# DLRM tower: three-layer feature interaction over embeddings, then a top MLP

A Trainium2 kernel in raw Bass, and a series of changes to it. Each change is traced through the code, then its result is given.

GPSIMD gathers embedding rows by indirect DMA, first into `E_0`, then a quarter of a group at a time into `E_q`; PE transposes them into `psP` and DVE copies them to `xp` and forms the pairwise products `PX`. Sixteen steps of 16 tiles follow. In each, PE computes `psT` from `H_bd` and `PX`, ACT copies it to `T_sb`, PE accumulates 78 segments into `psG` for `G2_sb`, and DVE's `keep` fills `kept`, which SP sends to `kept_out`. Meanwhile `next_h` prepares the next step's `H_bd` through `PT`, `psH` and `H_sb`, and after the last step PE contracts the kept sums with the weights and runs the top layers. The five engine streams are ordered only by explicit semaphores, with thresholds that grow with the step number.

## The inputs

The reference program's inputs, by name, type and shape:

~~~text
dense_ctx: float32 [512, 16]
ids: int32 [512, 32]
tbl_0: float32 [12500, 64]
tbl_1: float32 [125000, 64]
tbl_2: float32 [1000, 64]
tbl_3: float32 [12500, 64]
tbl_4: float32 [125000, 64]
tbl_5: float32 [1250, 64]
tbl_6: float32 [12500, 64]
tbl_7: float32 [1250, 64]
tbl_8: float32 [12500, 64]
tbl_9: float32 [125000, 64]
tbl_10: float32 [1250, 64]
tbl_11: float32 [1000, 64]
tbl_12: float32 [1000, 64]
tbl_13: float32 [1000, 64]
tbl_14: float32 [12500, 64]
tbl_15: float32 [1000, 64]
tbl_16: float32 [1250, 64]
tbl_17: float32 [1250, 64]
tbl_18: float32 [12500, 64]
tbl_19: float32 [1250, 64]
tbl_20: float32 [12500, 64]
tbl_21: float32 [1000, 64]
tbl_22: float32 [1250, 64]
tbl_23: float32 [1250, 64]
tbl_24: float32 [12500, 64]
tbl_25: float32 [1000, 64]
tbl_26: float32 [1000, 64]
tbl_27: float32 [1000, 64]
tbl_28: float32 [1250, 64]
tbl_29: float32 [1000, 64]
tbl_30: float32 [1000, 64]
tbl_31: float32 [1000, 64]
W_top1: float32 [272, 512]
b_top1: float32 [512]
W_top2: float32 [512, 256]
b_top2: float32 [256]
W_top3: float32 [256, 1]
L0_rec_W0: float32 [128, 1024]
L0_rec_b0: float32 [128]
L0_rec_W1: float32 [128, 2048]
L0_rec_b1: float32 [128]
L0_rec_W2: float32 [128, 2048]
L0_rec_b2: float32 [128]
~~~

## The kernel

This version passes the check below.

~~~python
from contextlib import ExitStack
import concourse.bass as bass
from concourse import mybir
FP32 = mybir.dt.float32
INT32 = mybir.dt.int32
ALU = mybir.AluOpType
ACT = mybir.ActivationFunctionType
B, NF, K = 512, 32, 64
C = 64
P = 128
DENSE = 16
GROUPS = B // P
TILES = 16
STEPS = B // 2 // TILES
QUARTERS = 4
FQ = NF // QUARTERS
PAIRS = NF * (NF + 1) // 2
COLS = PAIRS + NF
HALFCOLS = COLS // 2
CHUNKS = [(c, min(P, PAIRS - c)) for c in range(0, PAIRS, P)]
NCH = len(CHUNKS)
LOT = 4
BANK = 512
G1COLS, G0COLS = TILES * NF, 2 * (TILES // 4) * NF
KEEP = G1COLS + G0COLS
SLOTS = 4
FIRST_LOOKUPS = STEPS - QUARTERS
def pair_at(z):
    return 32 * z if z < 16 else 33 * (31 - z) + 1
def g2_segments():
    out = []
    for z in range(NF):
        low = min(z, 16)
        if low:
            out.append((z, pair_at(0) + z, 32, 0, low))
        if z > 16:
            out.append((z, pair_at(16) + z, -33, 16, z - 16))
        out.append((z, pair_at(z) + z, 1, z, NF - z))
    return out
def dlrm_tower(nc, dense_ctx, ids, tables, W_top1, b_top1, W_top2, b_top2, W_top3,
               W0, b0, W1, b1, W2, b2, y_out):
    ctx = ExitStack()
    with ctx:
        def sb(name, shape, dt=FP32):
            return ctx.enter_context(nc.sbuf_tensor(name, shape, dt))
        def ps(name, shape):
            return ctx.enter_context(nc.psum_tensor(name, shape, FP32))
        def sem(name):
            return ctx.enter_context(nc.semaphore(name))
        XCOLS, PCOLS = GROUPS * NF * K, TILES * COLS
        xp = sb("xp", [P, XCOLS + PCOLS])
        XT = xp[:, 0:XCOLS].rearrange("p (g z s) -> p g z s", g=GROUPS, z=NF)
        PX = xp[:, XCOLS:XCOLS + PCOLS].rearrange("p (t c) -> p t c", t=TILES)
        T_flat = sb("T_sb", [P, TILES * COLS])
        T_sb = T_flat[:, :].rearrange("p (t c) -> p t c", t=TILES)
        PT = sb("PT", [P, SLOTS, BANK])
        E_q = sb("E_q", [P, FQ, K])
        H_sb = sb("H_sb", [P, 2, BANK])
        H_bd = sb("H_bd", [P, TILES, P])
        W1_bd = sb("W1_bd", [P, NF, P])
        b1_bd = sb("b1_bd", [P, P])
        W0T = sb("W0T", [P, NCH, C])
        G2_flat = sb("G2_sb", [P, NF * B // 2])
        G2_sb = G2_flat[:, :].rearrange("p (y s) -> p y s", y=NF)
        kept = sb("kept", [P, KEEP])
        ident = sb("ident", [P, P])
        ids_0 = sb("ids_0", [P, NF], INT32)
        ids_g = sb("ids_g", [P, NF], INT32)
        Wt1 = sb("Wt1", [P, 2, 512])
        Wt1d = sb("Wt1d", [DENSE, 512])
        Wt2 = sb("Wt2", [P, 4, 256])
        Wt3 = sb("Wt3", [P, 2])
        dT = sb("dT", [DENSE, B])
        b0_col = sb("b0_col", [P, 1])
        zb = sb("zb", [P, 2])
        zb64 = sb("zb64", [P, 2])
        bt1 = sb("bt1", [P, 4])
        bt2 = sb("bt2", [P, 2])
        raw = XCOLS
        W0_raw = xp[:, raw:raw + 1024].rearrange("p (i z) -> p i z", z=NF)
        W1_raw = xp[:, raw + 1024:raw + 3072].rearrange("p (i z) -> p i z", z=NF)
        W2_raw = xp[:, raw + 3072:raw + 5120].rearrange("p (i z) -> p i z", z=NF)
        W0_sym = xp[0:C, raw + 5120:raw + 5120 + PAIRS]
        d_raw = xp[:, raw + 5888:raw + 5888 + GROUPS * DENSE].rearrange("p (g d) -> p g d", g=GROUPS)
        E_0 = G2_flat[:, 0:NF * K].rearrange("p (z k) -> p z k", z=NF)
        W2T_new = T_flat[:, 0:4096].rearrange("p (y o) -> p y o", y=NF)
        W0z_new = T_flat[:, 4096:6144].rearrange("p (y o) -> p y o", y=NF)
        W1h_new = T_flat[:, 6144:8192].rearrange("p (z o) -> p z o", z=NF)
        W2T = xp[:, 0:4096].rearrange("p (y o) -> p y o", y=NF)
        G01 = xp[:, 4096:4096 + STEPS * KEEP].rearrange("p (n c) -> p n c", n=STEPS)
        G1_all = G01[:, :, 0:G1COLS].rearrange("p n (z t) -> p n z t", z=NF)
        G0_all = G01[:, :, G1COLS:KEEP].rearrange("p n (h y q) -> p n h y q", h=2, y=NF)
        W0z = PT[:, :, :].rearrange("p a b -> p (a b)").rearrange("p (y o) -> p y o", y=NF)
        W1h = H_bd[:, :, :].rearrange("p a b -> p (a b)").rearrange("p (z o) -> p z o", z=NF)
        zA = T_flat[:, 0:512]
        zB = T_flat[:, 512:1024]
        h1 = T_flat[:, 1024:3072].rearrange("p (m b) -> p m b", m=4)
        h2 = T_flat[:, 3072:4096].rearrange("p (m b) -> p m b", m=2)
        y_sb = T_flat[0:1, 4096:4608]
        weights_out = nc.dram_tensor("weights_out", [P, 8192], FP32, kind="Internal").ap()
        kept_out = nc.dram_tensor("kept_out", [STEPS, P, KEEP], FP32, kind="Internal").ap()
        psT = ps("psT", [P, 4, BANK])
        psP = ps("psP", [P, 2, BANK])
        psH = ps("psH", [P, BANK])
        psG = ps("psG", [P, BANK])
        small_in = sem("small_in")
        w0_in, w1_in, w2_in = sem("w0_in"), sem("w1_in"), sem("w2_in")
        ids0_in, idsg_in = sem("ids0_in"), sem("idsg_in")
        zeroed = sem("zeroed")
        w0_sym = sem("w0_sym")
        zb_ready = sem("zb_ready")
        w_tr = sem("w_tr")
        w_evac = sem("w_evac")
        w_spilled = sem("w_spilled")
        first_rows = [sem(f"first_rows{q}") for q in range(QUARTERS)]
        rows_in = sem("rows_in")
        lookups_begun = sem("lookups_begun")
        x_tr = sem("x_tr")
        x_evac = sem("x_evac")
        px_ready = sem("px_ready")
        p_tr = sem("p_tr")
        p_evac = sem("p_evac")
        p_used = sem("p_used")
        h_evac = sem("h_evac")
        h_tr = sem("h_tr")
        hbd_ready = sem("hbd_ready")
        t_ready = sem("t_ready")
        t_evac = sem("t_evac")
        g0_ready = sem("g0_ready")
        g0_evac = sem("g0_evac")
        g1_kept = sem("g1_kept")
        kept_sent = sem("kept_sent")
        g2_ready = sem("g2_ready")
        g2_evac = sem("g2_evac")
        w2t_in, w0z_in, w1h_in, g01_in = sem("w2t_in"), sem("w0z_in"), sem("w1h_in"), sem("g01_in")
        z0_ready, z1_ready, z2_ready = sem("z0_ready"), sem("z1_ready"), sem("z2_ready")
        z_evac = sem("z_evac")
        h1_ready, h1_evac = sem("h1_ready"), sem("h1_evac")
        h2_ready, h2_evac = sem("h2_ready"), sem("h2_evac")
        y_ready, y_evac, y_sent = sem("y_ready"), sem("y_evac"), sem("y_sent")
        LOTS = 2 * 2 * NCH
        N_ZERO = 3
        W_BANKS = NF // 4 + NF // 8 + NF // 4 + 2
        SMALL = 13
        block = ctx.enter_context(nc.Block())
        @block.sync
        def _(sp):
            sp.dma_start(ids_0[:, :], ids[0:P, :]).then_inc(ids0_in, 16)
            sp.dma_start(W0_raw.rearrange("p i z -> p (i z)"), W0).then_inc(w0_in, 16)
            sp.dma_start(W1_raw.rearrange("p i z -> p (i z)"), W1).then_inc(w1_in, 16)
            sp.dma_start(W2_raw.rearrange("p i z -> p (i z)"), W2).then_inc(w2_in, 16)
            sp.dma_start(d_raw, dense_ctx.rearrange("(g p) d -> p g d", p=P)).then_inc(w2_in, 16)
            sp.dma_start(Wt1[:, :, :], W_top1[0:2 * P, :].rearrange("(a p) n -> p a n", p=P)).then_inc(small_in, 16)
            sp.dma_start(Wt1d[:, :], W_top1[2 * P:2 * P + DENSE, :]).then_inc(small_in, 16)
            sp.dma_start(Wt2[:, :, :], W_top2.rearrange("(a p) n -> p a n", p=P)).then_inc(small_in, 16)
            sp.dma_start(Wt3[:, :], W_top3.rearrange("(a p) o -> p (a o)", p=P),
                         allow_slow_non_contiguous=True).then_inc(small_in, 16)
            sp.dma_start(bt1[:, :], b_top1.rearrange("(m p) -> p m", p=P),
                         allow_slow_non_contiguous=True).then_inc(small_in, 16)
            sp.dma_start(bt2[:, :], b_top2.rearrange("(m p) -> p m", p=P),
                         allow_slow_non_contiguous=True).then_inc(small_in, 16)
            for lot in range(2):
                sp.dma_start(b0_col[C * lot:C * lot + C, :], b0[0:C].unsqueeze(1)).then_inc(small_in, 16)
            sp.dma_start(zb[0:C, 0:1], b0[C:P].unsqueeze(1)).then_inc(small_in, 16)
            sp.dma_start(zb[C:P, 0:1], b1[C:P].unsqueeze(1)).then_inc(small_in, 16)
            sp.dma_start(zb[:, 1:2], b2.unsqueeze(1)).then_inc(small_in, 16)
            sp.wait_ge(zeroed, N_ZERO)
            for h in range(2):
                sp.dma_start(b1_bd[C * h:C * h + C, C * h:C * h + C],
                             b1[0:C].unsqueeze(0).broadcast_to([C, C])).then_inc(small_in, 16)
            sp.wait_ge(w_evac, W_BANKS)
            sp.dma_start(weights_out, T_flat[:, 0:8192]).then_inc(w_spilled, 16)
            with sp.Fori(0, STEPS) as n:
                sp.wait_ge(g1_kept, n + 1)
                sp.wait_ge(g0_evac, n + 1)
                sp.dma_start(kept_out[bass.ds(n, 1), :, :].rearrange("a p c -> (a p) c"), kept[:, :])\
                  .then_inc(kept_sent, 16)
            sp.wait_ge(w_spilled, 16)
            sp.wait_ge(p_used, LOTS // 2 * STEPS)
            sp.dma_start(W0z.rearrange("p y o -> p (y o)"), weights_out[:, 4096:6144]).then_inc(w0z_in, 16)
            sp.wait_ge(px_ready, STEPS)
            sp.dma_start(W2T.rearrange("p y o -> p (y o)"), weights_out[:, 0:4096]).then_inc(w2t_in, 16)
            sp.wait_ge(g0_ready, STEPS)
            sp.dma_start(W1h.rearrange("p z o -> p (z o)"), weights_out[:, 6144:8192]).then_inc(w1h_in, 16)
            sp.wait_ge(kept_sent, 16 * STEPS)
            sp.dma_start(G01, kept_out.rearrange("n p c -> p n c")).then_inc(g01_in, 16)
            sp.wait_ge(y_evac, 1)
            sp.dma_start(y_out.rearrange("(g h s) o -> o h g s", g=GROUPS, h=2),
                         y_sb.rearrange("o (h g s) -> o h g s", h=2, g=GROUPS)).then_inc(y_sent, 16)
            sp.wait_ge(y_sent, 16)
        @block.gpsimd
        def _(pool):
            nc.gpsimd.memset(ident[:, :], 0.0).then_inc(zeroed, 1)
            nc.gpsimd.memset(b1_bd[:, :], 0.0).then_inc(zeroed, 1)
            nc.gpsimd.memset(H_bd[:, :, :], 0.0).then_inc(zeroed, 1)
            pool.wait_ge(zeroed, N_ZERO)
            nc.gpsimd.affine_select(out=ident[:, :], in_=ident[:, :], compare_op=ALU.not_equal, fill=1.0,
                                    base=0, pattern=[[-1, P]], channel_multiplier=1).then_inc(zeroed, 1)
            pool.wait_ge(ids0_in, 16)
            for z in range(NF):
                nc.gpsimd.indirect_dma_start(
                    out=E_0[:, z, :], out_offset=None, in_=tables[z],
                    in_offset=bass.IndirectOffsetOnAxis(ap=ids_0[:, z:z + 1], axis=0),
                ).then_inc(first_rows[z // FQ], 16)
            with pool.Fori(1, GROUPS) as g:
                pool.wait_ge(rows_in, 16 * NF * (g - 1))
                pool.dma_start(ids_g[:, :], ids[bass.ds(g * P, P), :]).then_inc(idsg_in, 16)
                pool.wait_ge(idsg_in, 16 * g)
                for q in range(QUARTERS):
                    pool.wait_ge(x_tr, QUARTERS * g + q)
                    pool.sem_inc(lookups_begun, 1)
                    for z in range(FQ * q, FQ * q + FQ):
                        nc.gpsimd.indirect_dma_start(
                            out=E_q[:, z - FQ * q, :], out_offset=None, in_=tables[z],
                            in_offset=bass.IndirectOffsetOnAxis(ap=ids_g[:, z:z + 1], axis=0),
                        ).then_inc(rows_in, 16)
        @block.tensor
        def _(pe):
            mm = nc.tensor.matmul
            def transposed_to(out, rows, first, eye):
                n = rows.shape[1]
                return mm(out[first:first + n], rows, eye, start=True, stop=True, tile_position=(0, first))
            def x_transposes(rows, bank):
                for a in range(FQ):
                    for h in range(2):
                        last = transposed_to(psP[:, bank, K * a:K * a + K], rows[:, a, :], C * h,
                                             ident[:, C * h:C * h + C])
                last.then_inc(x_tr, 1)
            def lot_transposes(m, pr, c, lot):
                k = (pr * NCH + c) * 2 + lot
                c0, cn = CHUNKS[c]
                if k >= 2:
                    pe.wait_ge(p_evac, LOTS * m + k - 1)
                for a in range(LOT):
                    tile = (2 * pr + lot) * LOT + a
                    last = nc.tensor.transpose(psP[0:cn, k % 2, P * a:P * a + P],
                                               PX[:, tile, c0:c0 + cn], ident[:, :])
                last.then_inc(p_tr, 1)
            def h_matmuls(m, pr, c):
                cn = CHUNKS[c][1]
                k = (pr * NCH + c) * 2
                pe.wait_ge(p_evac, LOTS * m + k + 2)
                for lot in range(2):
                    last = mm(psH[C * lot:C * lot + C, :], W0T[0:cn, c, :], PT[0:cn, (k + lot) % SLOTS, :],
                              start=(c == 0), stop=(c == NCH - 1), tile_position=(0, C * lot))
                last.then_inc(p_used, 1)
            def h_transposes(m, pr):
                pe.wait_ge(h_evac, 2 * m + pr + 1)
                for a in range(LOT):
                    last = nc.tensor.transpose(psT[:, pr, P * a:P * a + P], H_sb[:, pr, P * a:P * a + P],
                                               ident[:, :])
                last.then_inc(h_tr, 1)
            def next_h(m, g2):
                for pr in range(2):
                    for c in range(NCH):
                        for lot in range(2):
                            lot_transposes(m, pr, c, lot)
                        if c == 0 and pr == 1:
                            h_matmuls(m, 0, NCH - 1)
                            g2(2)
                            h_transposes(m, 0)
                        if c == 1 and pr == 1:
                            h_matmuls(m, 1, 0)
                        elif c:
                            h_matmuls(m, pr, c - 1)
                        g2(5)
                h_matmuls(m, 1, NCH - 1)
                g2(3)
                h_transposes(m, 1)
            count = [0]
            def next_bank():
                k = count[0]
                count[0] += 1
                if k >= 4:
                    pe.wait_ge(w_evac, k - 3)
                return psT[:, k % 4, :]
            pe.wait_ge(zeroed, N_ZERO + 1)
            pe.wait_ge(w1_in, 16)
            for z in range(0, NF, 4):
                bank = next_bank()
                for a in range(4):
                    for h in range(2):
                        last = transposed_to(bank[:, P * a:P * a + P], W1_raw[:, 0:C, z + a], C * h, ident[:, :])
                last.then_inc(w_tr, 1)
            pe.wait_ge(w0_in, 16)
            for y in range(0, NF, 8):
                bank = next_bank()
                for a in range(8):
                    for j in range(4):
                        last = transposed_to(bank[:, C * a:C * a + C], W0_raw[:, :, y + a], NF * j, ident[:, C:P])
                last.then_inc(w_tr, 1)
            pe.wait_ge(w2_in, 32)
            for y in range(0, NF, 4):
                bank = next_bank()
                for a in range(4):
                    for h in range(2):
                        last = transposed_to(bank[:, P * a:P * a + P], W2_raw[:, 0:C, y + a], C * h, ident[:, :])
                last.then_inc(w_tr, 1)
            bank = next_bank()
            for g in range(GROUPS):
                last = nc.tensor.transpose(bank[0:DENSE, P * g:P * g + P], d_raw[:, g, :], ident[:, :])
            last.then_inc(w_tr, 1)
            pe.wait_ge(w0_sym, 3)
            bank = next_bank()
            for c, (c0, cn) in enumerate(CHUNKS):
                last = nc.tensor.transpose(bank[0:cn, C * c:C * c + C], W0_sym[:, c0:c0 + cn], ident[0:C, 0:C])
            last.then_inc(w_tr, 1)
            for q in range(QUARTERS):
                pe.wait_ge(first_rows[q], 16 * FQ)
                if q >= 2:
                    pe.wait_ge(x_evac, q - 1)
                x_transposes(E_0[:, FQ * q:FQ * q + FQ, :], q % 2)
            pe.wait_ge(w_evac, W_BANKS)
            pe.wait_ge(px_ready, 1)
            next_h(0, lambda count: None)
            pe.wait_ge(small_in, 16 * (SMALL))
            def step(n, lookups, last_step):
                if lookups:
                    pe.wait_ge(rows_in, 16 * FQ * (n + 1))
                    pe.wait_ge(p_evac, LOTS * (n + 1))
                    x_transposes(E_q, 1)
                pe.wait_ge(hbd_ready, 4 * (n + 1))
                pe.wait_ge(g0_evac, n)
                for t in range(TILES):
                    if t >= 2:
                        pe.wait_ge(t_evac, TILES * n + t - 1)
                    for a in range(2):
                        last = mm(psT[:, 2 * (t % 2) + a, 0:HALFCOLS], H_bd[:, t, :],
                                  PX[:, t, HALFCOLS * a:HALFCOLS * (a + 1)], start=True, stop=True)
                    last.then_inc(t_ready, 1)
                segments = g2_segments()
                done = [0]
                G = psG[:, :].rearrange("p (t y) -> p t y", y=NF)
                def g2(count):
                    for z, col, by, y, cnt in segments[done[0]:done[0] + count]:
                        end = col + by * cnt if by > 0 else col + by * (cnt - 1) - 1
                        last = mm(G[:, :, y:y + cnt], W1_bd[:, z, :], T_sb[:, :, col:min(end, COLS):by],
                                  start=False, stop=(done[0] == len(segments) - 1))
                        done[0] += 1
                        if done[0] == len(segments):
                            last.then_inc(g2_ready, 1)
                pe.wait_ge(g2_evac, n)
                mm(psG[:, :], b1_bd[:, :], PX[:, :, PAIRS:COLS], start=True, stop=False)
                pe.wait_ge(t_evac, TILES * (n + 1))
                g2(1)
                for t in range(TILES):
                    for h in range(2):
                        x = PX[C * h:C * h + C, t, PAIRS:COLS]
                        j, q = t % 4, t // 4
                        last = mm(psT[NF * j:NF * j + NF, 2 + h, NF * q:NF * q + NF], x, x,
                                  start=True, stop=True, tile_position=(C * h, NF * j))
                last.then_inc(g0_ready, 1)
                g2(26)
                if not last_step:
                    pe.wait_ge(px_ready, n + 2)
                    if lookups:
                        pe.wait_ge(x_evac, QUARTERS + n + 1)
                    next_h(n + 1, g2)
                g2(len(segments))
            with pe.Fori(0, FIRST_LOOKUPS) as n:
                step(n, True, False)
            with pe.Fori(FIRST_LOOKUPS, STEPS - 1) as n:
                step(n, False, False)
            step(STEPS - 1, False, True)
            pe.wait_ge(w0z_in, 16)
            pe.wait_ge(w1h_in, 16)
            pe.wait_ge(g01_in, 16)
            pe.wait_ge(t_evac, TILES * STEPS)
            for z in range(NF):
                for h in range(2):
                    for j in (2 * h, 2 * h + 1):
                        r = slice(NF * j, NF * j + NF)
                        last0 = mm(psT[0:C, j, 0:P].rearrange("p (h n q) -> p n h q", h=2, n=STEPS),
                                   W0z[r, z, :], G0_all[r, :, :, z, :],
                                   start=(z == 0), stop=(z == NF - 1), tile_position=(NF * j, 0))
                    r = slice(C * h, C * h + C)
                    last1 = mm(psP[C:P, h, 0:256].rearrange("p (n t) -> p n t", n=STEPS),
                               W1h[r, z, :], G1_all[r, :, z, :],
                               start=(z == 0), stop=(z == NF - 1), tile_position=(C * h, C))
            last0.then_inc(z0_ready, 1)
            last1.then_inc(z1_ready, 1)
            pe.wait_ge(w2t_in, 16)
            pe.wait_ge(g2_evac, STEPS)
            for y in range(NF):
                for h in range(2):
                    r = slice(C * h, C * h + C)
                    last = mm((psH, psG)[h][:, 0:256], W2T[r, y, :], G2_sb[r, y, :],
                              start=(y == 0), stop=(y == NF - 1), tile_position=(C * h, 0))
            last.then_inc(z2_ready, 1)
            pe.wait_ge(z_evac, 8)
            for m in range(4):
                cols = slice(P * m, P * m + P)
                mm(psT[:, m, :], Wt1[:, 0, cols], zA, start=True, stop=False)
                mm(psT[:, m, :], Wt1[:, 1, cols], zB, start=False, stop=False)
                mm(psT[:, m, :], Wt1d[:, cols], dT[:, :], start=False, stop=True).then_inc(h1_ready, 1)
            for a in range(4):
                pe.wait_ge(h1_evac, a + 1)
                for m in range(2):
                    last = mm(psP[:, m, :], Wt2[:, a, P * m:P * m + P], h1[:, a, :],
                              start=(a == 0), stop=(a == 3))
            last.then_inc(h2_ready, 1)
            pe.wait_ge(h2_evac, 2)
            for a in range(2):
                last = mm(psH[0:1, :], Wt3[:, a:a + 1], h2[:, a, :], start=(a == 0), stop=(a == 1))
            last.then_inc(y_ready, 1)
        @block.scalar
        def _(act):
            copy = nc.scalar.copy
            act.wait_ge(zeroed, N_ZERO)
            act.wait_ge(w0_sym, 1)
            k = 0
            for z in range(0, NF, 4):
                bank = psT[:, k % 4, :].rearrange("p (a o) -> p a o", a=4)
                act.wait_ge(w_tr, k + 1)
                for h in range(2):
                    copy(W1_bd[C * h:C * h + C, z:z + 4, C * h:C * h + C], bank[C * h:C * h + C, :, 0:C])
                copy(W1h_new[:, z:z + 4, :], bank[:, :, C:P]).then_inc(w_evac, 1)
                k += 1
            for y in range(0, NF, 8):
                act.wait_ge(w_tr, k + 1)
                copy(W0z_new[:, y:y + 8, :], psT[:, k % 4, :].rearrange("p (a o) -> p a o", a=8))\
                    .then_inc(w_evac, 1)
                k += 1
            for y in range(0, NF, 4):
                act.wait_ge(w_tr, k + 1)
                copy(W2T_new[:, y:y + 4, :], psT[:, k % 4, :].rearrange("p (a o) -> p a o", a=4))\
                    .then_inc(w_evac, 1)
                k += 1
            act.wait_ge(w_tr, k + 1)
            copy(dT[:, :].rearrange("d (h g s) -> d g h s", h=2, g=GROUPS),
                 psT[0:DENSE, k % 4, :].rearrange("d (g h s) -> d g h s", g=GROUPS, h=2)).then_inc(w_evac, 1)
            k += 1
            act.wait_ge(w_tr, k + 1)
            copy(W0T[:, 0:NCH - 1, :], psT[:, k % 4, 0:C * (NCH - 1)].rearrange("p (c i) -> p c i", i=C))
            cn = CHUNKS[-1][1]
            copy(W0T[0:cn, NCH - 1, :], psT[0:cn, k % 4, C * (NCH - 1):C * NCH]).then_inc(w_evac, 1)
            act.wait_ge(small_in, 16 * (SMALL))
            def lot_copies(m, pr, c):
                cn = CHUNKS[c][1]
                for lot in range(2):
                    k = (pr * NCH + c) * 2 + lot
                    act.wait_ge(p_tr, LOTS * m + k + 1)
                    if not (isinstance(m, int) and m == 0 and k < SLOTS):
                        act.wait_ge(p_used, LOTS // 2 * m + k // 2 - 1)
                    copy(PT[0:cn, k % SLOTS, :], psP[0:cn, k % 2, :]).then_inc(p_evac, 1)
            def h_copy(m, pr):
                act.wait_ge(p_used, LOTS // 2 * m + NCH * (pr + 1))
                nc.scalar.activation(H_sb[:, pr, :], psH[:, :], ACT.Identity, bias=b0_col[:, :])\
                    .then_inc(h_evac, 1)
            def h_blocks(m, pr):
                act.wait_ge(h_tr, 2 * m + pr + 1)
                for h in range(2):
                    r = slice(C * h, C * h + C)
                    out = H_bd[r, 2 * LOT * pr:2 * LOT * (pr + 1), C * h:C * h + C]
                    copy(out.rearrange("p (l a) i -> p l a i", l=2),
                         psT[r, pr, :].rearrange("p (a l i) -> p l a i", l=2, i=C)).then_inc(hbd_ready, 1)
            def next_h(m):
                for pr in range(2):
                    for c in range(NCH):
                        lot_copies(m, pr, c)
                        if c == 0 and pr == 1:
                            h_copy(m, 0)
                            h_blocks(m, 0)
                h_copy(m, 1)
                h_blocks(m, 1)
            next_h(0)
            act.wait_ge(w_spilled, 16)
            def step(n, last_step):
                act.wait_ge(g2_ready, n)
                act.wait_ge(g1_kept, n)
                for t in range(TILES):
                    act.wait_ge(t_ready, TILES * n + t + 1)
                    copy(T_sb[:, t, :].rearrange("p (a c) -> p a c", a=2),
                         psT[:, 2 * (t % 2):2 * (t % 2) + 2, 0:HALFCOLS]).then_inc(t_evac, 1)
                if not last_step:
                    next_h(n + 1)
                act.wait_ge(g2_ready, n + 1)
                copy(G2_sb[:, :, bass.ds(n * TILES, TILES)],
                     psG[:, :].rearrange("p (t y) -> p y t", y=NF)).then_inc(g2_evac, 1)
            with act.Fori(0, STEPS - 1) as n:
                step(n, False)
            step(STEPS - 1, True)
            act.wait_ge(zb_ready, 1)
            act.wait_ge(z0_ready, 1)
            for j in range(4):
                nc.scalar.activation(zA[0:C, j:B:4], psT[0:C, j, 0:P], ACT.Identity,
                                     bias=zb64[0:C, 0:1]).then_inc(z_evac, 1)
            act.wait_ge(z1_ready, 1)
            for h in range(2):
                nc.scalar.activation(zA[C:P, 256 * h:256 * h + 256], psP[C:P, h, 0:256], ACT.Identity,
                                     bias=zb64[C:P, 0:1]).then_inc(z_evac, 1)
            act.wait_ge(z2_ready, 1)
            for h in range(2):
                nc.scalar.activation(zB[:, 256 * h:256 * h + 256], (psH, psG)[h][:, 0:256], ACT.Identity,
                                     bias=zb64[:, 1:2]).then_inc(z_evac, 1)
            for m in range(4):
                act.wait_ge(h1_ready, m + 1)
                nc.scalar.activation(h1[:, m, :], psT[:, m, :], ACT.Relu, bias=bt1[:, m:m + 1])\
                    .then_inc(h1_evac, 1)
            act.wait_ge(h2_ready, 1)
            for m in range(2):
                nc.scalar.activation(h2[:, m, :], psP[:, m, :], ACT.Relu, bias=bt2[:, m:m + 1])\
                    .then_inc(h2_evac, 1)
            act.wait_ge(y_ready, 1)
            copy(y_sb, psH[0:1, :]).then_inc(y_evac, 1)
        @block.vector
        def _(dve):
            tt = nc.vector.tensor_tensor
            nc.vector.memset(W1_bd[:, :, :], 0.0).then_inc(w0_sym, 1)
            dve.wait_ge(w0_in, 16)
            for z in range(NF - 1):
                at = pair_at(z)
                tt(W0_sym[:, at + z + 1:at + NF], W0_raw[0:C, z, z + 1:NF], W0_raw[0:C, z + 1:NF, z], ALU.add)
            flat = W0_raw[0:C, :, :].rearrange("p i z -> p (i z)")
            nc.vector.tensor_copy(W0_sym[:, 0:33 * 15 + 1:33], flat[:, 0:33 * 15 + 1:33]).then_inc(w0_sym, 1)
            last_at = pair_at(31) + 31
            nc.vector.tensor_copy(W0_sym[:, last_at:last_at + 32 * 15 + 1:32],
                                  flat[:, 33 * 31:33 * 15:-33]).then_inc(w0_sym, 1)
            dve.wait_ge(small_in, 16 * (SMALL))
            nc.vector.tensor_scalar_mul(zb64[:, :], zb[:, :], float(K)).then_inc(zb_ready, 1)
            def x_copy(bank, out):
                nc.vector.tensor_copy(out, psP[:, bank, :].rearrange("p (a s) -> p a s", a=FQ)).then_inc(x_evac, 1)
            def products(xt):
                for z in range(NF):
                    at = pair_at(z)
                    tt(PX[:, :, at + z:at + NF], xt(z, NF).rearrange("p z s -> p s z"),
                       xt(z, z + 1).rearrange("p z s -> p s z").broadcast_to([P, TILES, NF - z]), ALU.mult)
                nc.vector.tensor_copy(PX[:, :, PAIRS:COLS], xt(0, NF).rearrange("p z s -> p s z"))\
                    .then_inc(px_ready, 1)
            for q in range(QUARTERS):
                dve.wait_ge(x_tr, q + 1)
                x_copy(q % 2, XT[:, 0, FQ * q:FQ * q + FQ, :])
            dve.wait_ge(x_evac, QUARTERS)
            dve.wait_ge(w_tr, W_BANKS)
            products(lambda a, b: XT[:, 0, a:b, 0:TILES])
            X_rows = xp[:, 0:XCOLS].rearrange("p (u s) -> p u s", s=K)
            def keep(n):
                dve.wait_ge(t_evac, TILES * (n + 1))
                dve.wait_ge(kept_sent, 16 * n)
                nc.vector.tensor_copy(kept[:, 0:G1COLS].rearrange("p (z t) -> p t z", z=NF),
                                      T_sb[:, :, PAIRS:COLS]).then_inc(g1_kept, 1)
                for h in range(2):
                    c0 = G1COLS + h * G0COLS // 2
                    last = nc.vector.tensor_copy(
                        kept[:, c0:c0 + G0COLS // 2].rearrange("p (y q) -> p q y", y=NF),
                        psT[:, 2 + h, 0:G0COLS // 2].rearrange("p (q y) -> p q y", y=NF))
                last.then_inc(g0_evac, 1)
            def step(g, q, n, lookups):
                if lookups:
                    dve.wait_ge(x_tr, QUARTERS + n + 1)
                    x_copy(1, X_rows[:, bass.ds((g + 1) * NF + q * FQ, FQ), :])
                    dve.wait_ge(x_evac, QUARTERS + n + 1)
                dve.wait_ge(g0_ready, n + 1)
                if q < QUARTERS - 1:
                    products(lambda a, b: X_rows[:, bass.ds(g * NF + a, b - a), TILES * (q + 1):TILES * (q + 2)])
                else:
                    products(lambda a, b: X_rows[:, bass.ds((g + 1) * NF + a, b - a), 0:TILES])
                keep(n)
            with dve.Fori(0, GROUPS - 1) as g:
                for q in range(QUARTERS):
                    step(g, q, QUARTERS * g + q, True)
            for q in range(QUARTERS - 1):
                step(GROUPS - 1, q, QUARTERS * (GROUPS - 1) + q, False)
            dve.wait_ge(g0_ready, STEPS)
            keep(STEPS - 1)
_TABLES = [f"tbl_{f}" for f in range(NF)]
_INS = ["dense_ctx", "ids", *_TABLES, "W_top1", "b_top1", "W_top2", "b_top2", "W_top3",
        "L0_rec_W0", "L0_rec_b0", "L0_rec_W1", "L0_rec_b1", "L0_rec_W2", "L0_rec_b2"]
def kernel(**inputs):
    import numpy as _np
    import concourse.bacc as _bacc
    from concourse import mybir as _mybir
    from concourse.bass_utils import run_bass_kernel_spmd as _run
    nc = _bacc.Bacc("TRN2", target_bir_lowering=False, num_devices=1)
    arrays, aps = {}, {}
    for name in _INS:
        a = _np.ascontiguousarray(inputs[name])
        arrays[f"in_{name}"] = a
        aps[name] = nc.dram_tensor(f"in_{name}", a.shape, _mybir.dt.from_np(a.dtype), kind="ExternalInput").ap()
    y = nc.dram_tensor("y", [B, 1], _mybir.dt.float32, kind="ExternalOutput").ap()
    dlrm_tower(nc, aps["dense_ctx"], aps["ids"], [aps[t] for t in _TABLES],
               aps["W_top1"], aps["b_top1"], aps["W_top2"], aps["b_top2"], aps["W_top3"],
               aps["L0_rec_W0"], aps["L0_rec_b0"], aps["L0_rec_W1"], aps["L0_rec_b1"],
               aps["L0_rec_W2"], aps["L0_rec_b2"], y)
    r = _run(nc, [arrays], core_ids=[0])
    return r.results[0]["y"]
~~~

## The check

Each version is built for the chip and then run in the instruction-level simulator with its race detector on. The run must end, and the outputs must be finite and agree with the reference within bounds. A version can fail by a data race (a PSUM bank conflict among them), a semaphore race, a deadlock, NaN or inf, wrong values, a read of memory that it has not written, or a refusal by the build. The simulator fills memory that was never written with NaN and refuses most reads of bytes that still belong to an earlier tile.

## Change 1, to the kernel above

~~~diff
--- before.py
+++ after.py
@@ -314,6 +314,7 @@
             pe.wait_ge(px_ready, 1)
             next_h(0, lambda count: None)
             pe.wait_ge(small_in, 16 * (SMALL))
+            pe.sem_inc(g2_ready, 1)
             def step(n, lookups, last_step):
                 if lookups:
                     pe.wait_ge(rows_in, 16 * FQ * (n + 1))
~~~

The change has PE add one to `g2_ready` ahead of its step loops and leaves every wait on that semaphore as printed. Two things are to be checked: whether ACT's wait for `g2_ready` at `n + 1` holds the copy from `psG` until that step's last `g2` matmul is done, and whether its wait at `n` keeps `T_sb` from being overwritten while earlier `g2` matmuls read it.

In step n ACT ends with `act.wait_ge(g2_ready, n + 1)` and the copy from `psG`. The matmul that closes the 78 segments of a step adds one, so a count starting at 1 meets n + 1 once step n - 1 is closed. Through step 14 `next_h(n + 1)` stands before the copy: PE issues segment 78 ahead of `h_matmuls(m, 1, NCH - 1)`, whose `p_used` ACT awaits in `h_copy`, and the Trainium skill (TensorE: Matmul & The Clock Gate) has matmuls end in program order.

`step(STEPS - 1, True)` runs no `next_h`. The count is 1 + 15 = 16, and ACT's last tie to PE is `t_ready` at 256, the final `H_bd` matmul. PE's next matmul is the bias one into `psG`, so nothing orders ACT's read of that bank behind PE's write.

For `T_sb`, each copy also waits for `t_ready` at `TILES * n + t + 1`, from a matmul issued after every `g2` matmul of step n - 1. That place holds; the last copy from `psG` does not.

Verdict: it fails with a data race.

Result: the version failed with a data race.

~~~text
PsumBankConflict: PSUM bank conflict (core 0): Activation READ(psG) and the earlier PE WRITE(psG) both use PSUM bank 7, partitions 0-31, and nothing orders them: the earlier instruction is PE instruction #4427 and engine Activation is only synchronized with PE instructions through #4426. Two engines may not access one 2048-byte PSUM bank within the same 32-partition quadrant at the same time, reads included and whether or not their bytes overlap (here partitions 0-127 on PE and 0-127 on Activation): the bank is one single-ported RAM per partition and the hardware does not arbitrate. On trn2 the NEFF runs to completion and NRT reports TRAINIUM_NC_ERROR_TYPE_PSUM_COLLISION (NRT_EXEC_COMPLETED_WITH_ERR, code 1004), a colliding read can return corrupted data and a colliding Activation or DVE write is mostly dropped; measured for every pairing of a PE write, an Activation read or write and a DVE read or write in one block, clean across quadrants and across banks. Order the two with a semaphore wait, or put them on different banks. (neuron-cc's scheduler fences such pairs, in a pass concourse does not run; Tile serializes the accesses to each PSUM bank.)
[cut]
~~~

## Change 2, to the kernel above

~~~diff
--- before.py
+++ after.py
@@ -114,13 +114,13 @@
         w_spilled = sem("w_spilled")
         first_rows = [sem(f"first_rows{q}") for q in range(QUARTERS)]
         rows_in = sem("rows_in")
-        lookups_begun = sem("lookups_begun")
         x_tr = sem("x_tr")
         x_evac = sem("x_evac")
         px_ready = sem("px_ready")
         p_tr = sem("p_tr")
         p_evac = sem("p_evac")
         p_used = sem("p_used")
+        h_ready = sem("h_ready")
         h_evac = sem("h_evac")
         h_tr = sem("h_tr")
         hbd_ready = sem("hbd_ready")
@@ -208,7 +208,7 @@
                 pool.wait_ge(idsg_in, 16 * g)
                 for q in range(QUARTERS):
                     pool.wait_ge(x_tr, QUARTERS * g + q)
-                    pool.sem_inc(lookups_begun, 1)
+                    pool.wait_ge(ids0_in, 16)
                     for z in range(FQ * q, FQ * q + FQ):
                         nc.gpsimd.indirect_dma_start(
                             out=E_q[:, z - FQ * q, :], out_offset=None, in_=tables[z],
@@ -244,6 +244,8 @@
                     last = mm(psH[C * lot:C * lot + C, :], W0T[0:cn, c, :], PT[0:cn, (k + lot) % SLOTS, :],
                               start=(c == 0), stop=(c == NCH - 1), tile_position=(0, C * lot))
                 last.then_inc(p_used, 1)
+                if c == NCH - 1:
+                    pe.nop().then_inc(h_ready, 1)
             def h_transposes(m, pr):
                 pe.wait_ge(h_evac, 2 * m + pr + 1)
                 for a in range(LOT):
@@ -444,7 +446,7 @@
                         act.wait_ge(p_used, LOTS // 2 * m + k // 2 - 1)
                     copy(PT[0:cn, k % SLOTS, :], psP[0:cn, k % 2, :]).then_inc(p_evac, 1)
             def h_copy(m, pr):
-                act.wait_ge(p_used, LOTS // 2 * m + NCH * (pr + 1))
+                act.wait_ge(h_ready, 2 * m + pr + 1)
                 nc.scalar.activation(H_sb[:, pr, :], psH[:, :], ACT.Identity, bias=b0_col[:, :])\
                     .then_inc(h_evac, 1)
             def h_blocks(m, pr):
~~~

The change adds a semaphore `h_ready`, incremented by a PE `nop` after each final `h_matmuls`, makes `h_copy` wait on it, and replaces the `lookups_begun` increment with a wait on `ids0_in`. Two things are to be checked: whether the lookups into `E_q` stay ordered behind the transposes that read it, and whether `h_ready` reaches its count only once the matmuls into `psH` have completed.

Pool issues the lookups of trip g, quarter q behind `pool.wait_ge(x_tr, QUARTERS * g + q)`. PE adds to `x_tr` on the last transpose of each `x_transposes`: four times for `E_0`, then once in each of steps 0 to 11 for `E_q`. At g = 1, q = 1 the threshold 5 means step 0 has read `E_q`. No line waits for `lookups_begun`, and Pool had already waited for `ids0_in` at 16, so this order stands.

`h_copy(0, 0)` waits for `h_ready` at 1, which `pe.nop()` adds. The Trainium skill (PSUM — Partial Sum Buffer) classes a nop as a sequencer instruction, which waits until earlier instructions are dispatched, not complete. The count 2 * m + pr + 1 is right in number, yet says nothing of the two chunk 4 matmuls just ahead.

ACT's other ties here come from `lot_copies(0, 1, 0)`: `p_tr` at 12, set by a transpose issued before those matmuls, and `p_used` at 4, chunks 0 to 3. The activation can read `psH` while PE still writes chunk 4 into that bank.

Verdict: it fails with a data race.

Result: the version failed with a data race.

~~~text
PsumBankConflict: PSUM bank conflict (core 0): Activation READ(psH) and the earlier PE WRITE(psH) both use PSUM bank 6, partitions 0-31, and nothing orders them: the earlier instruction is PE instruction #386 and engine Activation is only synchronized with PE instructions through #385. Two engines may not access one 2048-byte PSUM bank within the same 32-partition quadrant at the same time, reads included and whether or not their bytes overlap (here partitions 0-63 on PE and 0-127 on Activation): the bank is one single-ported RAM per partition and the hardware does not arbitrate. On trn2 the NEFF runs to completion and NRT reports TRAINIUM_NC_ERROR_TYPE_PSUM_COLLISION (NRT_EXEC_COMPLETED_WITH_ERR, code 1004), a colliding read can return corrupted data and a colliding Activation or DVE write is mostly dropped; measured for every pairing of a PE write, an Activation read or write and a DVE read or write in one block, clean across quadrants and across banks. Order the two with a semaphore wait, or put them on different banks. (neuron-cc's scheduler fences such pairs, in a pass concourse does not run; Tile serializes the accesses to each PSUM bank.)
[cut]
~~~

## Change 3, to the kernel above

~~~diff
--- before.py
+++ after.py
@@ -531,12 +531,14 @@
                 dve.wait_ge(x_tr, q + 1)
                 x_copy(q % 2, XT[:, 0, FQ * q:FQ * q + FQ, :])
             dve.wait_ge(x_evac, QUARTERS)
+            dve.sem_inc(g0_evac, 1)
+            dve.sem_inc(g1_kept, 1)
             dve.wait_ge(w_tr, W_BANKS)
             products(lambda a, b: XT[:, 0, a:b, 0:TILES])
             X_rows = xp[:, 0:XCOLS].rearrange("p (u s) -> p u s", s=K)
             def keep(n):
                 dve.wait_ge(t_evac, TILES * (n + 1))
-                dve.wait_ge(kept_sent, 16 * n)
+                dve.wait_ge(kept_sent, 16 * (n + 1))
                 nc.vector.tensor_copy(kept[:, 0:G1COLS].rearrange("p (z t) -> p t z", z=NF),
                                       T_sb[:, :, PAIRS:COLS]).then_inc(g1_kept, 1)
                 for h in range(2):
~~~

The change has DVE add one to `g0_evac` and `g1_kept` before the first products, and raises the `kept_sent` threshold in `keep` by 16. Two things are to be checked: whether each send to `kept_out` reads `kept` only after `keep` has filled it for that step, and whether the waits of PE and ACT on these semaphores still protect `psT` and `T_sb` from early overwriting.

For n = 0 SP waits for `g1_kept` and `g0_evac` at 1, then sends all of `kept`. DVE's two `sem_inc` supply both counts before the first `products`. The only writes to `kept` are the copies in `keep`, and `keep(0)` now waits for `kept_sent` at 16 * (0 + 1) = 16. Only SP's first send can bring that count to 16. The order is thus forced: the send reads `kept` and lands before DVE may write any of it, so it reads memory that was never written.

PE and ACT wait in step n for `g0_evac` and `g1_kept` at n, which 1 + (n - 1) calls of `keep` now meet. PE's matmuls for t = 1 write banks 2 and 3 of `psT`, which `keep(n - 1)` reads, and the `px_ready` PE has awaited comes before that `keep`. ACT can likewise overwrite `T_sb` under it. These are second faults: each needs the reads of a `keep`, and the earliest one, `keep(0)`, starts only after the bad send.

Verdict: it reads memory that it has not written, or goes out of bounds.

Result: the version read memory that it had not written, or went out of bounds.

~~~text
RuntimeError: Attempt to read data for sbuf tensor kept (id: 16) accessed memory that's uninitialized
~~~

## Change 4, to the kernel above

~~~diff
--- before.py
+++ after.py
@@ -169,20 +169,20 @@
                 sp.dma_start(b1_bd[C * h:C * h + C, C * h:C * h + C],
                              b1[0:C].unsqueeze(0).broadcast_to([C, C])).then_inc(small_in, 16)
             sp.wait_ge(w_evac, W_BANKS)
-            sp.dma_start(weights_out, T_flat[:, 0:8192]).then_inc(w_spilled, 16)
+            sp.dma_start(weights_out, T_flat[:, 0:8192]).then_inc(kept_sent, 16)
             with sp.Fori(0, STEPS) as n:
-                sp.wait_ge(g1_kept, n + 1)
-                sp.wait_ge(g0_evac, n + 1)
+                sp.wait_ge(g1_kept, n + 2)
+                sp.wait_ge(g0_evac, n + 2)
                 sp.dma_start(kept_out[bass.ds(n, 1), :, :].rearrange("a p c -> (a p) c"), kept[:, :])\
                   .then_inc(kept_sent, 16)
-            sp.wait_ge(w_spilled, 16)
+            sp.wait_ge(kept_sent, 16)
             sp.wait_ge(p_used, LOTS // 2 * STEPS)
             sp.dma_start(W0z.rearrange("p y o -> p (y o)"), weights_out[:, 4096:6144]).then_inc(w0z_in, 16)
             sp.wait_ge(px_ready, STEPS)
             sp.dma_start(W2T.rearrange("p y o -> p (y o)"), weights_out[:, 0:4096]).then_inc(w2t_in, 16)
             sp.wait_ge(g0_ready, STEPS)
             sp.dma_start(W1h.rearrange("p z o -> p (z o)"), weights_out[:, 6144:8192]).then_inc(w1h_in, 16)
-            sp.wait_ge(kept_sent, 16 * STEPS)
+            sp.wait_ge(kept_sent, 16 * (STEPS + 1))
             sp.dma_start(G01, kept_out.rearrange("n p c -> p n c")).then_inc(g01_in, 16)
             sp.wait_ge(y_evac, 1)
             sp.dma_start(y_out.rearrange("(g h s) o -> o h g s", g=GROUPS, h=2),
@@ -203,7 +203,7 @@
                     in_offset=bass.IndirectOffsetOnAxis(ap=ids_0[:, z:z + 1], axis=0),
                 ).then_inc(first_rows[z // FQ], 16)
             with pool.Fori(1, GROUPS) as g:
-                pool.wait_ge(rows_in, 16 * NF * (g - 1))
+                pool.wait_ge(x_tr, QUARTERS * g)
                 pool.dma_start(ids_g[:, :], ids[bass.ds(g * P, P), :]).then_inc(idsg_in, 16)
                 pool.wait_ge(idsg_in, 16 * g)
                 for q in range(QUARTERS):
@@ -314,13 +314,14 @@
             pe.wait_ge(px_ready, 1)
             next_h(0, lambda count: None)
             pe.wait_ge(small_in, 16 * (SMALL))
+            pe.sem_inc(g2_ready, 1)
             def step(n, lookups, last_step):
                 if lookups:
                     pe.wait_ge(rows_in, 16 * FQ * (n + 1))
                     pe.wait_ge(p_evac, LOTS * (n + 1))
                     x_transposes(E_q, 1)
                 pe.wait_ge(hbd_ready, 4 * (n + 1))
-                pe.wait_ge(g0_evac, n)
+                pe.wait_ge(g0_evac, n + 1)
                 for t in range(TILES):
                     if t >= 2:
                         pe.wait_ge(t_evac, TILES * n + t - 1)
@@ -339,7 +340,7 @@
                         done[0] += 1
                         if done[0] == len(segments):
                             last.then_inc(g2_ready, 1)
-                pe.wait_ge(g2_evac, n)
+                pe.wait_ge(g2_evac, n + 1)
                 mm(psG[:, :], b1_bd[:, :], PX[:, :, PAIRS:COLS], start=True, stop=False)
                 pe.wait_ge(t_evac, TILES * (n + 1))
                 g2(1)
@@ -380,7 +381,7 @@
             last0.then_inc(z0_ready, 1)
             last1.then_inc(z1_ready, 1)
             pe.wait_ge(w2t_in, 16)
-            pe.wait_ge(g2_evac, STEPS)
+            pe.wait_ge(g2_evac, STEPS + 1)
             for y in range(NF):
                 for h in range(2):
                     r = slice(C * h, C * h + C)
@@ -464,17 +465,18 @@
                 h_copy(m, 1)
                 h_blocks(m, 1)
             next_h(0)
-            act.wait_ge(w_spilled, 16)
+            act.wait_ge(kept_sent, 16)
+            act.sem_inc(g2_evac, 1)
             def step(n, last_step):
-                act.wait_ge(g2_ready, n)
-                act.wait_ge(g1_kept, n)
+                act.wait_ge(g2_ready, n + 1)
+                act.wait_ge(g1_kept, n + 1)
                 for t in range(TILES):
                     act.wait_ge(t_ready, TILES * n + t + 1)
                     copy(T_sb[:, t, :].rearrange("p (a c) -> p a c", a=2),
                          psT[:, 2 * (t % 2):2 * (t % 2) + 2, 0:HALFCOLS]).then_inc(t_evac, 1)
                 if not last_step:
                     next_h(n + 1)
-                act.wait_ge(g2_ready, n + 1)
+                act.wait_ge(g2_ready, n + 2)
                 copy(G2_sb[:, :, bass.ds(n * TILES, TILES)],
                      psG[:, :].rearrange("p (t y) -> p y t", y=NF)).then_inc(g2_evac, 1)
             with act.Fori(0, STEPS - 1) as n:
@@ -531,12 +533,14 @@
                 dve.wait_ge(x_tr, q + 1)
                 x_copy(q % 2, XT[:, 0, FQ * q:FQ * q + FQ, :])
             dve.wait_ge(x_evac, QUARTERS)
+            dve.sem_inc(g0_evac, 1)
+            dve.sem_inc(g1_kept, 1)
             dve.wait_ge(w_tr, W_BANKS)
             products(lambda a, b: XT[:, 0, a:b, 0:TILES])
             X_rows = xp[:, 0:XCOLS].rearrange("p (u s) -> p u s", s=K)
             def keep(n):
                 dve.wait_ge(t_evac, TILES * (n + 1))
-                dve.wait_ge(kept_sent, 16 * n)
+                dve.wait_ge(kept_sent, 16 * (n + 1))
                 nc.vector.tensor_copy(kept[:, 0:G1COLS].rearrange("p (z t) -> p t z", z=NF),
                                       T_sb[:, :, PAIRS:COLS]).then_inc(g1_kept, 1)
                 for h in range(2):
~~~

The change starts `g0_evac`, `g1_kept`, `g2_ready` and `g2_evac` one higher with shifted waits, counts the weight spill on `kept_sent`, and gates the `ids_g` reload on `x_tr`. Two things are to be checked: whether each `kept_sent` threshold is met only after the transfers it stands for have landed, and whether `x_tr` at `QUARTERS * g` implies that all lookups using the old `ids_g` are finished.

The spill is the first transfer counted on `kept_sent`, and ACT waits for 16 before overwriting `T_sb`. Send 0 needs `g1_kept` at 2, the `sem_inc` plus `keep(0)`; `keep(0)` waits for `t_evac` at 16, which ACT gives only past its own wait. In general `keep(n)` waits for 16 * (n + 1), the spill and sends 0 to n - 1, while send n needs `keep(n)`. One transfer is in flight at a time, so none can fill another's count, the hazard that the Trainium skill (DMA: Bandwidth & Descriptors) describes. 16 * 17 covers the spill and all 16 sends.

`x_tr` gets four from `E_0`, then one in each of steps 0 to 11, and `x_transposes` in step n follows `rows_in` at 128 * (n + 1). For g = 2 the threshold 8 means step 3 ran, so `rows_in` reached 512 = 32 * 16, every lookup of group 1. For g = 3, 12 gives 1024. At g = 1 nothing has used `ids_g`.

The shifted waits balance: `g2_evac` at n + 1 is one plus n copies, `g2_ready` at n + 2 one plus n + 1 closings.

Verdict: it passes the check.

Result: the version passed the check.

## Change 5, on top of change 4

~~~diff
--- before.py
+++ after.py
@@ -111,7 +111,6 @@
         zb_ready = sem("zb_ready")
         w_tr = sem("w_tr")
         w_evac = sem("w_evac")
-        w_spilled = sem("w_spilled")
         first_rows = [sem(f"first_rows{q}") for q in range(QUARTERS)]
         rows_in = sem("rows_in")
         lookups_begun = sem("lookups_begun")
@@ -340,7 +339,7 @@
                         done[0] += 1
                         if done[0] == len(segments):
                             last.then_inc(g2_ready, 1)
-                pe.wait_ge(g2_evac, n + 1)
+                pe.wait_ge(g2_evac, n)
                 mm(psG[:, :], b1_bd[:, :], PX[:, :, PAIRS:COLS], start=True, stop=False)
                 pe.wait_ge(t_evac, TILES * (n + 1))
                 g2(1)
@@ -381,7 +380,7 @@
             last0.then_inc(z0_ready, 1)
             last1.then_inc(z1_ready, 1)
             pe.wait_ge(w2t_in, 16)
-            pe.wait_ge(g2_evac, STEPS + 1)
+            pe.wait_ge(g2_evac, STEPS)
             for y in range(NF):
                 for h in range(2):
                     r = slice(C * h, C * h + C)
~~~

The change deletes the declaration of `w_spilled` and lowers PE's two thresholds on `g2_evac` by one, while ACT's initial increment of it stays. Two things are to be checked: whether the bias matmul that restarts `psG` is ordered behind ACT's copy of the previous step, and whether the final matmuls that read `G2_sb` and write `psG` are ordered behind the last step's copy.

In step n the bias matmul into `psG` waits for `g2_evac` at n, which ACT's `sem_inc` and n - 1 copies meet, so this wait no longer covers the copy of step n - 1. Another does: the tile loop before it waits for `t_evac` at `TILES * n + t - 1`, up to 16n + 14. ACT gives those by `T_sb` copies of step n, queued behind the `psG` copy of step n - 1 on a strict FIFO engine. That place holds. `w_spilled` has no use left in the version it starts from.

The final matmuls wait for `g2_evac` at 16, met by the `sem_inc` and the 15 copies of steps 0 to 14. PE's other tie is `t_evac` at 256, ACT's last `T_sb` copy. In the last step ACT has no `next_h`; the copy into `G2_sb` columns 240 to 255 comes after that `T_sb` copy.

The first final matmul, y = 0, h = 0, reads all 256 columns of `G2_sb[r, y, :]` with nothing ordering it behind this write. The h = 1 matmul would also write `psG` under the copy's read, but it is issued second.

Verdict: it fails with a data race.

Result: the version failed with a data race.

~~~text
RaceCondition: Single-core race (core 0)
READ(G2_sb) without proper synchronization with prior op WRITE(G2_sb) which is Activation instruction #727, but this READ is only synchronized with Activation instructions through #726.
Prior Instruction I-2489 : ACT TensorCopy wait:S[g2_ready]>=17 out=[dt.float32@G2_sb_set+240:[[8192, 128], [256, 32], [1, 16]]] in=[dt.float32@psG_set:[[512, 128], [1, 32], [32, 16]]]  update:S[g2_evac]++1
Current Instruction I-2003 :  PE Matmult wait:S[g2_evac]>=16 out=[dt.float32@psH_set:[[512, 128], [1, 256]]] in=[dt.float32@G2_sb_set:[[8192, 64], [1, 256]], dt.float32@xp_set:[[17152, 64], [1, 128]]] start_tensor_calc=True stop_tensor_calc=False tile_size=(64, 128) tile_position=(0, 0) 
~~~
